# A change to a kernel

A Trainium2 kernel in raw Bass for eight cores. Each change is traced through the code before it is run; then its result is given, and at the end why.

## The inputs

The reference program's inputs, by name, type and shape, before any split over the cores:

~~~text
L0_attn_x: float32 [4, 1024, 256]
L0_attn_Wq: float32 [256, 256]
L0_attn_bq: float32 [256]
L0_attn_Wk: float32 [256, 256]
L0_attn_bk: float32 [256]
L0_attn_Wv: float32 [256, 256]
L0_attn_bv: float32 [256]
L0_attn_W1: float32 [256, 256]
L0_attn_b1: float32 [256]
L0_attn_W2: float32 [1024, 256]
L0_attn_b2: float32 [1024]
L0_attn_W3: float32 [256, 1024]
L0_attn_b3: float32 [256]
L0_ffn_Wq: float32 [256, 256]
L0_ffn_Wk: float32 [256, 256]
L0_ffn_Wv: float32 [256, 256]
L0_ffn_Wo: float32 [256, 256]
L0_ffn_g1: float32 [256]
L0_ffn_b1: float32 [256]
L0_ffn_g2: float32 [256]
L0_ffn_b2: float32 [256]
L0_ffn_Wg: float32 [256, 8]
L0_ffn_W1: float32 [8, 256, 128]
L0_ffn_W2: float32 [8, 128, 256]
~~~

## The kernel

This version passes the check below. Parts that the changes do not touch are left out, as marked.

~~~python
import math
from contextlib import ExitStack
import concourse.bass as bass
from concourse import mybir
ACT = mybir.ActivationFunctionType
ALU = mybir.AluOpType
AX = mybir.AxisListType
F32 = mybir.dt.float32
F32R = mybir.dt.float32r
BF16 = mybir.dt.bfloat16
U32 = mybir.dt.uint32
CORES = 8
P = 128
NB, S, D = 4, 1024, 256
HID = 1024
NH, DK = 16, 16
NE, EH = 8, 128
T = S // P
K = D // P
HALF = 512
C = S // HALF
TH = T // C
M2 = HID // P
LN_EPS = 1e-5
NORM_FLOOR = 1e-24
PARTS = 3
NPOS = 6
STACK = NPOS * DK
SHIFT_ROWS = 2
SLOTS = 4
VW = 32
QUARTER = HALF // 4
class LayerNorm:
    def __init__(self, sb, nc, name, mhalf, groups, once=None, twice=0):
        tiles, self.groups, self.mhalf = groups[-1].stop, groups, mhalf
        self.columns = [[0] * (g < (len(groups) if once is None else once)) + [1] * (g < twice)
                        for g in range(len(groups))]
        self.stats = sb(f"{name}_stats", [P, tiles, 6])
        self.mean_var = sb(f"{name}_mean_var", [P, tiles, 2])
        self.spread = sb(f"{name}_spread", [P, tiles, 2 if twice else 1])
# ... lines 41 to 47 left out
    def moments(self, dve, g):
# ... lines 49 to 53 left out
        tiles = slice(some.start, some.stop)
        for u in self.columns[g]:
            scale, add = ((1.0, LN_EPS), (1.0 + LN_EPS, LN_EPS * LN_EPS))[u]
# ... lines 57 to 59 left out
        some, columns = self.groups[g], self.columns[g]
        tiles, factors = slice(some.start, some.stop), slice(columns[0], columns[-1] + 1)
# ... lines 62 to 70 left out
def three_products(pe, out, w, m, first, last):
    pe.matmul(out, w[0], m[0], start=first, stop=False)
    pe.matmul(out, w[0], m[1], start=False, stop=False)
    return pe.matmul(out, w[1], m[0], start=False, stop=last)
def build(nc, a, out):
    with ExitStack() as ctx:
        def sb(name, shape, dt=F32):
            return ctx.enter_context(nc.sbuf_tensor(name, shape, dt))
        size = {F32: 4, F32R: 4, BF16: 2}
        def region(*layers):
            held, buffers = [], []
            for layer in layers:
                held.append(sum(math.prod(shape[1:]) * size[dt] for _, shape, dt in layer))
            for layer in layers[:-1]:
                with ExitStack() as layer_ctx:
                    buffers += [layer_ctx.enter_context(nc.sbuf_tensor(*buffer)) for buffer in layer]
            buffers += [sb(*buffer) for buffer in layers[-1]]
            if held[-1] < max(held):
                sb(f"{layers[-1][0][0]}_room", [P, (max(held) - held[-1]) // 4])
            return buffers
        def weight_pair(name, shape):
            hi = sb(f"{name}_hi", shape, F32R)
            lo, raw = region([(f"{name}_lo", shape, F32R)], [(f"{name}_raw", shape, F32)])
            return (hi, lo), raw
        def flat(buffer):
            return buffer[:, :, :].rearrange("p a b -> p (a b)")
        def semaphore(name):
            return nc.alloc_semaphore(name)
        ident = sb("ident", [P, P])
        mhalf = sb("minus_half", [P, 2 * T])
        (wqk, wqk_raw), (wv, wv_raw), (w1, w1_raw) = (weight_pair(n, [P, K, w])
                                                      for n, w in (("wqk", 2 * D), ("wv", D), ("w1", D)))
        uqk, uv, uo = wqk, wv, w1
# ... lines 104 to 106 left out
        w3_hi, o_rows = region([("w3_hi", [P, M2, D], F32R)], [("o_rows", [P, TH, D], F32)])
# ... lines 108 to 113 left out
        y_rows = x_in[:, TH:T, :]
        tok = sb("tok", [P, T, D])
        qk, *u2 = region([("qk", [P, T, 2 * D], F32)], [(f"u2_{n}", [P, NE, D], F32R) for n in ("hi", "lo")])
        xn = qk[:, T // 2:T, :].rearrange("p t (u d) -> p (t u) d", u=2)
# ... lines 118 to 125 stand in the diff
                                     [("rows_v", [P, T, D], F32), ("q_parts", [P, K * PARTS, HALF], BF16)])
        *wide, probs = region([(f"wide_{n}", [P, M2, HALF], F32R) for n in ("hi", "lo")],
                              [("probs", [P, 2 * T, HALF], F32)])
        hidden = wide
        oT = [sb(f"oT_{n}", [P, K, HALF], F32R) for n in ("hi", "lo")]
        xfT = oT
        *h1T, rest32, vh, o_out = region([(f"h1T_{n}", [P, K, HALF], F32R) for n in ("hi", "lo")],
                                         [("rest32", [P, K, HALF], F32), ("vh", [P, 2, T, VW], F32),
# ... lines 134 to 150 left out
        inv_sum = sb("inv_sum", [P, 2, TH])
        banks = ctx.enter_context(nc.psum_tensor("banks", [P, 8, HALF], F32))
        X, Y = 0, 4
# ... lines 154 to 157 left out
        gate = sb("gate", [P, TH, NE])
# ... lines 159 to 162 left out
        gap_exp = sb("gap_exp", [P, TH])
        gap_sum = sb("gap_sum", [P, TH])
        share = sb("share", [P, TH, 2])
# ... lines 166 to 174 stand in the diff
                   "W3T": (*w3, w3_raw), "Uqk": (*uqk, wqk_raw), "Uv": (*uv, wv_raw), "U1": (*u1, u1_raw),
                   "U2": (*u2, u2_raw), "Uo": (*uo, w1_raw)}
        loaded = {n: semaphore(f"{n}_loaded") for n in weights}
        turn = {n: i for i, n in enumerate(weights)}
        hi_cut, first_cut, later_cut = (semaphore(f"weights_{n}") for n in ("hi_cut", "first_cut", "later_cut"))
        def load_weights(sp, n):
            sp.dma_start(weights[n][2][:, :, :], a[n].rearrange("(k p) n -> p k n", p=P))\
                .then_inc(loaded[n], 16)
        def cut_weights_hi(act, n):
            hi, lo, raw = weights[n]
            act.wait_ge(loaded[n], 16)
            act.activation(hi[:, :, :], raw[:, :, :], ACT.Copy).then_inc(hi_cut, 1)
        def cut_weights_lo(eng, n):
            hi, lo, raw = weights[n]
# ... lines 189 to 191 left out
        def wait_weights(pe, n):
            if turn[n] == 0:
                pe.wait_ge(first_cut, 1)
            else:
                pe.wait_ge(later_cut, turn[n])
        ident_zeroed, ident_ready = semaphore("ident_zeroed"), semaphore("ident_ready")
# ... lines 198 to 208 left out
        xT_ready, xT_hi, xT_lo = (semaphore(f"xT_{n}") for n in ("ready", "hi", "lo"))
# ... lines 210 to 214 left out
        qkT_ready, qkT_hi, qkT_lo = (semaphore(f"qkT_{n}") for n in ("ready", "hi", "lo"))
        tile_ready, f32_done = semaphore("tile_ready"), semaphore("f32_done")
        hi_done, lo_done = semaphore("hi_done"), semaphore("lo_done")
        o_ready, den_inverted, o_done = semaphore("o_ready"), semaphore("den_inverted"), semaphore("o_done")
# ... lines 219 to 225 stand in the diff
        unit_ready = semaphore("unit_ready")
        av_ready, av_copied, vh_ready = semaphore("av_ready"), semaphore("av_copied"), semaphore("vh_ready")
        q_loaded = [semaphore(f"q_loaded{n}") for n in range(SLOTS)]
        k_loaded = [semaphore(f"k_loaded{n}") for n in range(SLOTS)]
        shift_loaded = [semaphore(f"shift_loaded{n}") for n in range(SLOTS)]
        max_ready, max_read = semaphore("max_ready"), semaphore("max_read")
        neg_hi_done = semaphore("neg_hi_done")
        st_ready, exp_done, pv_done = semaphore("st_ready"), semaphore("exp_done"), semaphore("pv_done")
        o_copied = semaphore("o_copied")
# ... lines 235 to 249 stand in the diff
        CUT_H2 = [2 * T + K, 2 * T + 2 * K + M2]
        CUT_A = 2 * (T + K + M2)
# ... lines 252 to 259 left out
        UNITS = ((1, 0, 0, 2), (1, 1, 0, 3), (0, 0, 0, 0), (0, 1, 0, 1), (1, 0, 1, 2), (1, 1, 1, 3))
        EARLY_UNITS = 4
        AV_BANK = (4, 5, 0, 1)
        unit_stored = [semaphore(f"unit_stored{n}") for n in range(len(UNITS))]
        def unit_parts(n):
# ... lines 265 to 271 stand in the diff
        def transposed_step(j):
            return TH + 1 if j == 0 else step_base(j - 1) + (2 if j - 1 < NH - 2 else 1)
# ... lines 274 to 277 left out
        def _(sp):
            def store_unit(n):
# ... lines 280 to 284 left out
                sp.wait_ge(part3_done, n + 1)
                for first, many, src in zip((0, 3, 5), (3, 2, 1), sources):
                    sp.dma_start((q_dram, k_dram)[which][P * m:P * m + P, first:first + many,
                                                         HALF * c:HALF * c + HALF], src).then_inc(unit_stored[n], 16)
            def load_stack(stack, rows, sems, j):
                sp.dma_start(stack[0:STACK, j % SLOTS, :], rows[DK * j:DK * j + DK, :, :]
                             .rearrange("r a s -> (r a) s")).then_inc(sems[j % SLOTS], 16)
            def load_shift(j):
                sp.wait_ge(max_read, transposed_step(j))
                for row, src in ((STACK, neg_hi), (STACK + 1, neg_lo)):
                    sp.dma_start(q_stack[row:row + 1, j % SLOTS, :].rearrange("o (t p) -> o t p", p=P),
                                 src[:, j % 2, :]).then_inc(shift_loaded[j % SLOTS], 16)
            for g, two in enumerate(pairs):
                sp.dma_start(x_in[:, two.start:two.stop, :], xb[:, two.start:two.stop, :]).then_inc(x_loaded[g], 16)
            load_weights(sp, "WqkT")
            for dst, src in ((bqk_row[:, 0:D], a["bq"]), (bqk_row[:, D:2 * D], a["bk"]), (bv_row[:, 0, :], a["bv"]),
                             (bv_row[:, 1, :], a["bv"])):
                sp.dma_start(dst, src.to_broadcast([P, D])).then_inc(consts, 16)
            load_weights(sp, "WvT")
            sp.dma_start(b3_row[:, :], a["b3"].to_broadcast([P, D])).then_inc(consts, 16)
            for dst, src in ((b1_col, "b1"), (b2_col, "b2"), *((col[n], f"f{n}") for n in col)):
                sp.dma_start(dst[:, :], a[src]).then_inc(consts, 16)
            sp.dma_start(wg[:, :, :], a["Ug"].rearrange("(k p) n -> p k n", p=P)).then_inc(consts, 16)
            for n in ("W1T", "W2T", "W3T"):
                load_weights(sp, n)
            sp.wait_ge(v_ready, T // 2)
            for n in ("Uqk", "Uv", "U1"):
                load_weights(sp, n)
            sp.wait_ge(qkT_ready, 4 * K)
            load_weights(sp, "U2")
            sp.wait_ge(tile_ready, CUT_H1[1] + K)
# ... lines 316 to 318 left out
            sp.wait_ge(unit_stored[2], 3 * 16)
            sp.wait_ge(tile_ready, CUT_A)
# ... lines 321 to 323 left out
            for n in (0, 4):
                sp.wait_ge(unit_stored[n], 3 * 16)
            for j in range(SLOTS):
                load_stack(k_stack, k_dram, k_loaded, j)
                if j == 1:
                    store_unit(5)
            for n in (1, 3, 5):
# ... lines 331 to 336 stand in the diff
                    sp.wait_ge(st_ready, T * (j + 1))
                    load_stack(q_stack, q_dram, q_loaded, j + SLOTS)
                    load_stack(k_stack, k_dram, k_loaded, j + SLOTS)
            for t in range(TH):
                sp.wait_ge(out_done, t + 1)
                sp.dma_start(outb[:, t, :], y_rows[:, t, :]).then_inc(out_stored, 16)
            sp.wait_ge(out_stored, 16 * TH)
        @block.gpsimd
        def _(pool):
            pool.memset(mhalf[:, :], -0.5).then_inc(ident_zeroed, 1)
            pool.memset(ident[:, :], 0.0).then_inc(ident_zeroed, 1)
            pool.wait_ge(ident_zeroed, 2)
            pool.affine_select(out=ident[:, :], in_=ident[:, :], compare_op=ALU.not_equal, fill=1.0, base=0,
                               pattern=[[-1, P]], channel_multiplier=1).then_inc(ident_ready, 1)
# ... lines 351 to 355 left out
            pool.iota(lane[:, :, :], [[0, TH], [1, NE]], base=0, channel_multiplier=0,
                      allow_small_or_imprecise_dtypes=True).then_inc(prepared, 1)
# ... lines 358 to 363 left out
            for n in range(T // 4, T // 2):
                two = slice(2 * n, 2 * n + 2)
                pool.wait_ge(v_hi, n + 1)
                pool.tensor_tensor(v[1][:, two, 0:D], v32[:, n % 2, :, :], v[0][:, two, 0:D].bitcast(F32),
                                   ALU.subtract).then_inc(v_lo_rest, 1)
# ... lines 369 to 376 left out
            pool.memset(k_stack[STACK:STACK + SHIFT_ROWS, :, :], 1.0).then_inc(prepared, 1)
            pool.wait_ge(prepared, 2)
            pool.memset(vh[:, :, :, :], 1.0).then_inc(prepared, 1)
# ... lines 380 to 389 left out
            cut_weights_lo(pool, "Uo")
            def head_values(j):
                if j >= 2:
                    pool.wait_ge(pv_done, 4 * (j - 1))
# ... lines 394 to 416 stand in the diff
        def _(act):
            def cut_hi(n, hi):
                act.wait_ge(f32_done, n + 1)
                act.activation(hi, f32[:, n % 2, :], ACT.Copy).then_inc(hi_done, 1)
            def make(n, bank, func, **kw):
# ... lines 422 to 425 left out
                act.activation(f32[:, n % 2, :], banks[:, bank, :], func, **kw).then_inc(f32_done, 1)
# ... lines 427 to 432 left out
            def values_hi(n):
                act.wait_ge(v_biased, n + 1)
                act.activation(v[0][:, 2 * n:2 * n + 2, 0:D], v32[:, n % 2, :, :], ACT.Copy).then_inc(v_hi, 1)
            def qk_transposed_hi(tiles):
                for n in tiles:
                    which, c, k = 1 - n // (C * K), n // K % 2, n % K
                    act.wait_ge(qkT_ready, n + 1)
                    act.activation((qT, kT)[which][0][:, k, HALF * c:HALF * c + HALF], banks[:, Y + n % 4, :],
                                   ACT.Copy).then_inc(qkT_hi, 1)
# ... lines 442 to 451 left out
            def o_transposed_hi(c):
                for k in range(K):
                    act.wait_ge(oT_ready, K * c + k + 1)
                    act.activation(oT[0][:, k, :], banks[:, Y + k, :], ACT.Copy).then_inc(oT_hi, 1)
# ... lines 456 to 507 left out
            def first_part(n):
                which, m, c, bank = UNITS[n]
                act.wait_ge(unit_ready, n + 1)
                act.activation(unit_parts(n)[:, 0, :], banks[:, bank, :], ACT.Copy,
                               scale=1.0 if which else DK ** -0.5).then_inc(part1_done, 1)
            def second_part(n):
                act.wait_ge(rest_done, n + 1)
                act.activation(unit_parts(n)[:, 1, :], rest32[:, n % 2, :], ACT.Copy).then_inc(part2_done, 1)
# ... lines 516 to 541 left out
            def copy_o(j):
# ... lines 543 to 545 left out
                act.activation(o_out[:, j % 2, :], banks[:, PV + j % 2, 0:QUARTER], ACT.Copy).then_inc(o_copied, 1)
            def attention_hi(k):
                act.wait_ge(aoT_ready, k + 1)
                act.activation(aoT[0][:, k, :], banks[:, k, :], ACT.Copy).then_inc(aoT_hi, 1)
            for j in range(NH):
                for kt in range(T):
# ... lines 552 to 560 stand in the diff
                               scale=col["g2"][:, k:k + 1]).then_inc(xf_done, 1)
# ... lines 562 to 580 stand in the diff
                dve.wait_ge(hi_done, n + 1)
                dve.tensor_tensor(lo, f32[:, n % 2, :], hi.bitcast(F32), ALU.subtract).then_inc(lo_done, 1)
# ... lines 583 to 585 left out
            def attention_rows(c):
                for t in halves[c]:
                    bank = banks[:, (Y, X)[c] + t % 4, :]
                    dve.wait_ge(o_ready, t + 1)
                    dve.reciprocal(rden[:, t:t + 1], bank[:, D:D + 1]).then_inc(den_inverted, 1)
# ... lines 591 to 593 left out
            def o_transposed_lo(c):
                for k in range(K):
                    dve.wait_ge(oT_hi, K * c + k + 1)
                    dve.tensor_tensor(oT[1][:, k, :], banks[:, Y + k, :], oT[0][:, k, :].bitcast(F32),
                                      ALU.subtract).then_inc(oT_lo, 1)
            def values_biased(n):
# ... lines 600 to 602 left out
                dve.tensor_tensor(v32[:, n % 2, :, :], banks[:, X + n, :].rearrange("p (u d) -> p u d", u=2),
                                  bv_row[:, :, :], ALU.add).then_inc(v_biased, 1)
            def values_lo(n):
                two = slice(2 * n, 2 * n + 2)
                dve.wait_ge(v_hi, n + 1)
                dve.tensor_tensor(v[1][:, two, 0:D], v32[:, n % 2, :, :], v[0][:, two, 0:D].bitcast(F32),
                                  ALU.subtract).then_inc(v_lo, 1)
# ... lines 610 to 614 left out
            def qk_transposed_lo(n):
# ... lines 616 to 619 left out
                dve.tensor_tensor(dst[1][:, k, half], banks[:, Y + n % 4, :], dst[0][:, k, half].bitcast(F32),
                                  ALU.subtract).then_inc(qkT_lo, 1)
# ... lines 622 to 628 left out
            def first_residual(g):
# ... lines 630 to 632 left out
                for t in pairs[g]:
                    dve.wait_ge(h3_normed, t + 1)
                    dve.tensor_tensor(tok[:, t, :], tok[:, t, :], x_in[:, t, :], ALU.add).then_inc(x1_done, 1)
# ... lines 636 to 647 left out
            def unit_rest(n):
                which, m, c, bank = UNITS[n]
# ... lines 650 to 741 left out
            for t in range(TH):
                ln_z.normalise(dve, t, z[:, t, :], tok[:, t, :]).then_inc(z_done, 1)
# ... lines 744 to 747 left out
            def negated_maxima(j):
# ... lines 749 to 751 left out
                if j >= 2:
                    dve.wait_ge(shift_loaded[(j - 2) % SLOTS], 32 * ((j - 2) // SLOTS + 1))
                dve.tensor_scalar(neg_hi[:, j % 2, :], turned, -1.0, None, ALU.mult).then_inc(neg_hi_done, 1)
                dve.wait_ge(neg_hi_done, j + 1)
                dve.scalar_tensor_tensor(out=neg_lo[:, j % 2, :], in0=turned, scalar=-1.0, in1=neg_hi[:, j % 2, :],
                                         op0=ALU.mult, op1=ALU.subtract).then_inc(max_read, 1)
            def divide_head(j):
# ... lines 759 to 764 stand in the diff
                    .then_inc(o_divided, 1)
            def attention_lo(k):
# ... lines 767 to 772 stand in the diff
            for q in range(TH):
                tile_maximum(1, q, TH + 1 + q + 1)
            for j in range(NH):
                base, more = step_base(j), j + 2 < NH
                if more:
# ... lines 778 to 800 stand in the diff
                ln_m.wait_roots(dve, g)
                for t in some:
                    ln_m.normalise(dve, t, m_rows[:, t, :], z[:, t, :]).then_inc(m_normed, 1)
            for k in range(K):
                dve.wait_ge(xf_hi, k + 1)
                dve.tensor_tensor(xfT[1][:, k, :], xf32[:, k, :], xfT[0][:, k, :].bitcast(F32), ALU.subtract)\
                    .then_inc(xf_lo, 1)
            def after(step):
# ... lines 809 to 814 stand in the diff
            for t in range(TH):
                step(dve.max(top[:, t, :], gate[:, t, :]))
            after(5)
            step(dve.tensor_tensor(gap[:, :], top[:, :, 1], top[:, :, 0], ALU.subtract))
            for t in range(TH):
# ... lines 820 to 825 stand in the diff
            step(dve.reciprocal(share[:, :, 0], gap_sum[:, :]))
            after(13)
            step(dve.tensor_tensor(share[:, :, 1], gap_exp[:, :], share[:, :, 0], ALU.mult))
            for u in range(2):
                step(dve.tensor_tensor(picked[:, u, :, :], lane[:, :, :],
                                       top_lane[:, :, u:u + 1].to_broadcast([P, TH, NE]), ALU.is_equal))
            after(16)
            for u in range(2):
                step(dve.tensor_tensor(weighted[:, u, :, :], picked[:, u, :, :],
# ... lines 835 to 860 stand in the diff
                ln_o.wait_roots(dve, t)
                ln_o.normalise(dve, t, y_rows[:, t, :], y_rows[:, t, :]).then_inc(y_normed, 1)
                dve.wait_ge(y_normed, t + 1)
                dve.tensor_tensor(y_rows[:, t, :], y_rows[:, t, :], tok[:, t, :], ALU.add).then_inc(out_done, 1)
# ... lines 865 to 870 left out
        def _(pe):
# ... lines 872 to 906 left out
            def attend(c):
                for t in halves[c]:
                    bank, q = banks[:, (Y, X)[c] + t % 4, 0:D + 2], t % TH
# ... lines 910 to 956 left out
            def mlp_out(c, tiles):
                wait_weights(pe, "W3T")
                for t in tiles:
                    bank, q = banks[:, (X, Y)[c] + t % 4, 0:D], t % TH
# ... lines 961 to 1013 left out
            transpose_o(1)
            mlp_out(0, (0, 1))
# ... lines 1016 to 1022 stand in the diff
            def attention_input(c):
                for q in range(TH):
                    t = TH * c + q
                    if c == 1 and q >= 2:
                        fill(Y, FILL_ROWS[q - 2])
# ... lines 1028 to 1035 left out
            def project_unit(n):
                which, m, c, bank = UNITS[n]
# ... lines 1038 to 1071 left out
            def max_tile(j, q, step):
                slot = j % SLOTS
                if q == 0:
                    pe.wait_ge(q_loaded[slot], 16 * (j // SLOTS + 1))
                    pe.wait_ge(k_loaded[slot], 16 * (j // SLOTS + 1))
# ... lines 1077 to 1089 left out
            def transposed_scores(j, kt):
                n, slot, rows = T * j + kt, j % SLOTS, STACK + SHIFT_ROWS
                if kt == 0:
                    pe.wait_ge(shift_loaded[slot], 32 * (j // SLOTS + 1))
# ... lines 1094 to 1097 left out
            def weigh_values(j, kt):
                pe.wait_ge(exp_done, T * j + kt + 1)
                if kt == 0:
                    pe.wait_ge(vh_ready, j + 1)
                    if j >= 2:
                        pe.wait_ge(o_divided, j - 1)
                for u in range(4):
                    mm = pe.matmul(banks[VW * u:VW * u + VW, PV + j % 2, 0:QUARTER], vh[:, j % 2, kt, :],
                                   probs[:, (T * j + kt) % (2 * T), QUARTER * u:QUARTER * u + QUARTER],
                                   start=kt == 0, stop=kt == T - 1)
                if kt % 2 == 1:
                    mm.then_inc(pv_done, 1)
            def transpose_head(j):
# ... lines 1111 to 1116 stand in the diff
                mm.then_inc(aoT_ready, 1)
            fill(PV + 1, FILL_LOADS)
            for q in range(TH):
                max_tile(0, q, q + 1)
                fill(PV + 1, FILL_MAXIMA)
# ... lines 1122 to 1125 left out
            pe.wait_ge(prepared, 3)
            for j in range(NH):
                base, more = step_base(j), j + 2 < NH
                for kt in range(T):
# ... lines 1130 to 1134 left out
                    if more and kt >= 2 and kt % 2 == 0:
                        max_tile(j + 2, kt // 2, base + 2 + kt // 2)
                    if kt >= LAG and kt % 2 == 1:
                        weigh_values(j, kt - LAG)
                        weigh_values(j, kt - LAG + 1)
                    elif j > 0 and kt == 1:
                        weigh_values(j - 1, T - 2)
# ... lines 1142 to 1170 stand in the diff
                    mm = pe.matmul(banks[:, GATE_BANK, NE * t:NE * t + NE], xf32[:, k, P * t:P * t + P], wg[:, k, :],
# ... lines 1172 to 1225 stand in the diff
    f = {n.removeprefix("L0_ffn_"): np.asarray(v) for n, v in inputs.items() if n.startswith("L0_ffn_")}
    arrays = {"WqkT": np.concatenate([a["Wq"].T, a["Wk"].T], axis=1)}
    arrays |= {f"W{n}T": a[f"W{n}"].T for n in "v123"}
    arrays |= {n: a[n].reshape(1, -1) for n in ("bq", "bk", "bv", "b3")}
    arrays |= {n: a[n].reshape(-1, P).T for n in ("b1", "b2")}
    arrays |= {"Uqk": np.concatenate([f["Wq"], f["Wk"]], axis=1), "Uv": f["Wv"], "Uo": f["Wo"], "Ug": f["Wg"]}
# ... lines 1232 to 1245 left out
    for core in range(CORES):
# ... lines 1247 to 1251 left out
~~~

## The check

Each version is built for the chip and then run in the instruction-level simulator with its race detector on. The run must end, and the outputs must be finite and agree with the reference within bounds. A version can fail by a data race, a semaphore race, a deadlock, NaN or inf, wrong values, a read of memory that it has not written, or a refusal by the build. The simulator fills memory that was never written with NaN and refuses most reads of bytes that still belong to an earlier tile.

## Change 1, to the kernel above

~~~diff
--- before.py
+++ after.py
@@ -118,8 +118,8 @@
         u2_raw = xn
         (xT, u1_raw) = weight_pair("xT", [P, K, S])
         u1 = xT
-        *qT, k_parts, lifted = region([(f"qT_{n}", [P, K, S], F32R) for n in ("hi", "lo")],
-                                      [("k_parts", [P, K * PARTS, S], BF16)], [("lifted", [P, NE, HALF], F32)])
+        *qT, k_parts, moe_part = region([(f"qT_{n}", [P, K, S], F32R) for n in ("hi", "lo")],
+                                      [("k_parts", [P, K * PARTS, S], BF16)], [("moe_part", [P, 2, 2, D], F32)])
         kT = [sb(f"kT_{n}", [P, K, S], F32R) for n in ("hi", "lo")]
         axT = kT
         *v, rows_v, q_parts = region([(f"v_{n}", [P, T, D + 2], F32R) for n in ("hi", "lo")],
@@ -166,9 +166,7 @@
         picked = sb("picked", [P, 2, TH, NE])
         weighted = sb("weighted", [P, 2, TH, NE])
         cw = sb("cw", [P, TH, NE])
-        cw_pair = sb("cw_pair", [P, TH, 2 * NE], F32R)
-        cwT = flat(uv[0])[0:2 * NE, 0:HALF]
-        spread32, spread = (flat(w)[0:2 * NE, :].rearrange("r (e p) -> r e p", e=NE) for w in (wqk_raw, uqk[1]))
+        wo_last = wqk_raw
         q_dram = nc.dram_tensor("q_rows", [D, NPOS, HALF], BF16).ap()
         k_dram = nc.dram_tensor("k_rows", [D, NPOS, S], BF16).ap()
         weights = {"WqkT": (*wqk, wqk_raw), "WvT": (*wv, wv_raw), "W1T": (*w1, w1_raw), "W2T": (*w2, w2_raw),
@@ -219,7 +217,9 @@
         oT_ready, oT_hi, oT_lo = (semaphore(f"oT_{n}") for n in ("ready", "hi", "lo"))
         h3_ready, h3_biased, h3_normed = semaphore("h3_ready"), semaphore("h3_biased"), semaphore("h3_normed")
         x1_done = semaphore("x1_done")
-        prepared, spread_set = semaphore("buffers_prepared"), semaphore("spread_set")
+        prepared, rows_zeroed = semaphore("buffers_prepared"), semaphore("last_rows_zeroed")
+        wo_last_loaded, last_ready = semaphore("wo_last_loaded"), semaphore("last_heads_ready")
+        wo_added, last_added = semaphore("wo_added"), semaphore("last_heads_added")
         a_normed, z_done = semaphore("a_normed"), semaphore("z_done")
         part1_done, rest_done = semaphore("part1_done"), semaphore("rest_done")
         part2_done, part3_done = semaphore("part2_done"), semaphore("part3_done")
@@ -235,15 +235,12 @@
         o_turned, inv_done, o_divided = semaphore("o_turned"), semaphore("inv_done"), semaphore("o_divided")
         aoT_ready = semaphore("aoT_ready")
         aoT_hi, aoT_lo = semaphore("aoT_hi"), semaphore("aoT_lo")
-        wo_ready, x2_done, m_normed = semaphore("wo_ready"), semaphore("x2_done"), semaphore("m_normed")
+        wo_ready, m_normed = semaphore("wo_ready"), semaphore("m_normed")
         xfT_ready, xf_done, xf_hi, xf_lo = (semaphore(f"xf_{n}") for n in ("ready", "done", "hi", "lo"))
         gate_ready, choose, gap_exp_done = semaphore("gate_ready"), semaphore("choose"), semaphore("gap_exp_done")
-        cw_hi, cw_lo = semaphore("cw_hi"), semaphore("cw_lo")
-        cwT_ready, cwT_copied, cw_spread = semaphore("cwT_ready"), semaphore("cwT_copied"), semaphore("cw_spread")
-        up_ready, up_lifted, up_weighed = semaphore("up_ready"), semaphore("up_lifted"), semaphore("up_weighed")
-        up_hi = semaphore("up_hi")
-        up_lo = [semaphore(f"up_lo{n}") for n in range(2)]
-        down_ready, y_done, y_normed = semaphore("down_ready"), semaphore("y_done"), semaphore("y_normed")
+        up_ready, up_hi, up_lo = semaphore("up_ready"), semaphore("up_hi"), semaphore("up_lo")
+        down_ready, y_summed, y_normed = semaphore("down_ready"), semaphore("y_summed"), semaphore("y_normed")
+        part_scaled, part_added = semaphore("part_scaled"), semaphore("part_added")
         out_done, out_stored = semaphore("out_done"), semaphore("out_stored")
         CUT_P = [0, T]
         CUT_H1 = [2 * T, 2 * T + K + M2]
@@ -265,7 +262,12 @@
             which, m, c, _ = UNITS[n]
             return (q_parts, k_parts)[which][:, PARTS * m:PARTS * m + PARTS, HALF * c:HALF * c + HALF]
         ST, PV, LAG = 4, 6, 3
-        WIDE_BANK, CW_BANK, GATE_BANK, CWT_BANK = 2, (0, 1, 6), 6, 7
+        DIRECT = 2
+        WO_BANK, LAST_BANK = 2, ((0, 1, 0, 1), (4, 5, 6, 3))
+        GATE_BANK, UP_BANK, DOWN_BANK, FINAL_BANK = 6, (7, 0, 1), (2, 4), (7, 0, 1, 4)
+        def last_out(n, t):
+            column = D * (t // 2) if n == 0 else 0
+            return banks[:, LAST_BANK[n][t], column:column + D]
         HEAD0 = 2 * TH + 1
         def step_base(j):
             return HEAD0 + (TH + 1) * j
@@ -331,6 +333,11 @@
                 sp.wait_ge(unit_stored[n], 3 * 16)
             load_shift(0)
             for j in range(NH):
+                if j == SLOTS:
+                    for u in range(TH):
+                        sp.dma_start(wo_last[VW * u:VW * u + DK, :, 0:D],
+                                     a["Uo"][D - DIRECT * DK:D, :].rearrange("(n r) d -> r n d", n=DIRECT))\
+                            .then_inc(wo_last_loaded, 16)
                 if j + 1 < NH:
                     load_shift(j + 1)
                 if j + SLOTS < NH:
@@ -394,23 +401,18 @@
                 pool.tensor_copy(vh[:, j % 2, :, 0:DK], rows_v[:, :, DK * j:DK * j + DK]).then_inc(vh_ready, 1)
             pool.wait_ge(av_copied, T // 2)
             pool.wait_ge(prepared, 3)
+            pool.memset(o_rows[:, :, D - DIRECT * DK:D], 0.0).then_inc(rows_zeroed, 1)
             for j in range(NH):
                 head_values(j)
-            pool.wait_ge(vh_ready, NH)
-            pool.memset(spread32[:, :, :], 0.0).then_inc(spread_set, 1)
-            for n in range(2):
-                pool.wait_ge(spread_set, n + 1)
-                pool.affine_select(out=spread32[:, :, :], in_=spread32[:, :, :], compare_op=ALU.not_equal, fill=1.0,
-                                   base=-NE * n, pattern=[[-1, NE], [0, P]], channel_multiplier=1)\
-                    .then_inc(spread_set, 1)
-            pool.wait_ge(spread_set, 3)
-            pool.tensor_copy(spread[:, :, :], spread32[:, :, :]).then_inc(spread_set, 1)
             for g in range(len(own_pairs)):
                 ln_m.roots(pool, g)
-            for e in range(0, NE, 2):
-                pool.wait_ge(up_hi, e + 1)
-                pool.tensor_tensor(hidden[1][:, e, :], lifted[:, e, :], hidden[0][:, e, :].bitcast(F32), ALU.subtract)\
-                    .then_inc(up_lo[0], 1)
+            late = slice(TH // 2, TH)
+            for e in range(NE - 1):
+                pool.wait_ge(part_scaled, 2 * (e + 1))
+                if e > 0:
+                    pool.wait_ge(part_added, e)
+                pool.tensor_tensor(y_rows[:, late, :], moe_part[:, e % 2, :, :], (y_rows if e else z)[:, late, :],
+                                   ALU.add).then_inc(part_added, 1)
             for t in range(TH):
                 ln_o.roots(pool, t)
         @block.scalar
@@ -552,9 +554,9 @@
                     exponential(j, kt)
                     if kt == LAG and j > 0:
                         copy_o(j - 1)
+                    if (j, kt) in ((NH - 2, 4), (NH - 1, 1)):
+                        attention_hi(j - (NH - 2))
             copy_o(NH - 1)
-            attention_hi(0)
-            attention_hi(1)
             for k in range(K):
                 act.wait_ge(xfT_ready, k + 1)
                 act.activation(xf32[:, k, :], banks[:, k, :], ACT.Identity, bias=col["b2"][:, k:k + 1],
@@ -562,19 +564,25 @@
             for k in range(K):
                 act.wait_ge(xf_done, k + 1)
                 act.activation(xfT[0][:, k, :], xf32[:, k, :], ACT.Copy).then_inc(xf_hi, 1)
-            def lift(e):
+            def expert_hi(e):
                 act.wait_ge(up_ready, e + 1)
-                act.activation(lifted[:, e, :], banks[:, WIDE_BANK + e % 4, :], ACT.Relu).then_inc(up_lifted, 1)
+                act.activation(hidden[0][:, e, :], banks[:, UP_BANK[e % 3], :], ACT.Relu).then_inc(up_hi, 1)
+            def expert_scaled(e):
+                act.wait_ge(down_ready, 2 * (e + 1))
+                if e >= 2:
+                    act.wait_ge(part_added, e - 1)
+                for u in range(2):
+                    act.activation(moe_part[:, e % 2, u, :], banks[:, DOWN_BANK[e % 2] + 1, D * u:D * u + D], ACT.Copy,
+                                   scale=cw[:, 2 + u, e:e + 1]).then_inc(part_scaled, 1)
             act.wait_ge(choose, 6)
             act.activation(gap_exp[:, :], gap[:, :], ACT.Exp).then_inc(gap_exp_done, 1)
+            for e in range(3):
+                expert_hi(e)
             act.wait_ge(choose, 19)
-            act.activation(cw_pair[:, :, 0:NE], cw[:, :, :], ACT.Copy).then_inc(cw_hi, 1)
-            for n in range(NE + 4):
-                if n < NE:
-                    lift(n)
-                if n >= 4:
-                    act.wait_ge(up_weighed, n - 3)
-                    act.activation(hidden[0][:, n - 4, :], lifted[:, n - 4, :], ACT.Copy).then_inc(up_hi, 1)
+            for e in range(NE - 1):
+                expert_scaled(e)
+                if e + 3 < NE:
+                    expert_hi(e + 3)
         @block.vector
         def _(dve):
             def cut_lo(n, hi, lo):
@@ -759,6 +767,8 @@
                 turned = banks[:, PV + j % 2, QUARTER:QUARTER + P].rearrange("p (u r) -> p u r", u=TH)
                 dve.wait_ge(o_turned, j + 1)
                 dve.reciprocal(inv_sum[:, j % 2, :], turned[:, :, DK]).then_inc(inv_done, 1)
+                if j >= NH - DIRECT:
+                    return
                 dve.wait_ge(inv_done, j + 1)
                 dve.tensor_tensor(o_rows[:, :, DK * j:DK * j + DK], turned[:, :, 0:DK],
                                   inv_sum[:, j % 2, :].unsqueeze(2).to_broadcast([P, TH, DK]), ALU.mult)\
@@ -767,6 +777,13 @@
                 dve.wait_ge(aoT_hi, k + 1)
                 dve.tensor_tensor(aoT[1][:, k, :], banks[:, k, :], aoT[0][:, k, :].bitcast(F32), ALU.subtract)\
                     .then_inc(aoT_lo, 1)
+            def add_wo(k, two):
+                rows = z[:, 2 * two:2 * two + 2, :]
+                dve.wait_ge(wo_ready, 2 * k + two + 1)
+                if k > 0:
+                    dve.wait_ge(wo_added, two + 1)
+                dve.tensor_tensor(rows, banks[:, WO_BANK + two, :].rearrange("p (t d) -> p t d", t=2), rows, ALU.add)\
+                    .then_inc(wo_added, 1)
             for q in range(TH):
                 tile_maximum(0, q, q + 1)
             negated_maxima(0)
@@ -778,23 +795,36 @@
                     tile_maximum(j + 2, 0, base + 1)
                 if j + 1 < NH:
                     negated_maxima(j + 1)
+                if j >= NH - 2:
+                    attention_lo(j - (NH - 2))
+                if j == NH - 1:
+                    add_wo(0, 1)
+                    add_wo(1, 0)
                 if more:
                     for q in range(1, TH - 1):
                         tile_maximum(j + 2, q, base + 2 + q)
                 if j > 0:
                     divide_head(j - 1)
+                if j == NH - 2:
+                    dve.wait_ge(z_done, TH)
+                    add_wo(0, 0)
                 if more:
                     tile_maximum(j + 2, TH - 1, base + 1 + TH)
-            attention_lo(0)
+            def last_head_row(n, t):
+                dve.wait_ge(inv_done, NH - DIRECT + n + 1)
+                dve.wait_ge(last_ready, TH if n == 0 else TH + t + 1)
+                dve.wait_ge(*((wo_added, K + t // 2 + 1), (last_added, t + 1))[n])
+                dve.scalar_tensor_tensor(out=z[:, t, :], in0=last_out(n, t),
+                                         scalar=inv_sum[:, n, t:t + 1], in1=z[:, t, :], op0=ALU.mult, op1=ALU.add)\
+                    .then_inc(last_added, 1)
+            add_wo(1, 1)
+            for t in range(TH):
+                last_head_row(0, t)
             divide_head(NH - 1)
-            attention_lo(1)
-            dve.wait_ge(z_done, TH)
             for g, some in enumerate(own_pairs):
                 for t in some:
-                    dve.wait_ge(wo_ready, t + 1)
-                    dve.tensor_tensor(z[:, t, :], banks[:, WIDE_BANK + t, 0:D], z[:, t, :], ALU.add)\
-                        .then_inc(x2_done, 1)
-                    dve.wait_ge(x2_done, t + 1)
+                    last_head_row(1, t)
+                    dve.wait_ge(last_added, TH + t + 1)
                     ln_m.tile_stats(dve, t, z[:, t, :])
                 ln_m.moments(dve, g)
             for g, some in enumerate(own_pairs):
@@ -809,6 +839,11 @@
                 dve.wait_ge(choose, step)
             def step(instruction):
                 instruction.then_inc(choose, 1)
+            def expert_lo(e):
+                dve.wait_ge(up_hi, e + 1)
+                dve.scalar_tensor_tensor(out=hidden[1][:, e, :], in0=banks[:, UP_BANK[e % 3], :], scalar=0.0,
+                                         in1=hidden[0][:, e, :].bitcast(F32), op0=ALU.max, op1=ALU.subtract)\
+                    .then_inc(up_lo, 1)
             dve.wait_ge(gate_ready, 1)
             step(dve.tensor_copy(gate[:, :, :], banks[:, GATE_BANK, 0:TH * NE].rearrange("p (t e) -> p t e", e=NE)))
             after(1)
@@ -820,6 +855,7 @@
                 step(dve.max_index(top_at[:, t, :], top[:, t, :], gate[:, t, :]))
             after(10)
             step(dve.tensor_copy(top_lane[:, :, :], top_at[:, :, 0:2]))
+            expert_lo(0)
             dve.wait_ge(gap_exp_done, 1)
             step(dve.tensor_scalar(gap_sum[:, :], gap_exp[:, :], 1.0, None, ALU.add))
             after(12)
@@ -835,26 +871,26 @@
                                        share[:, :, u:u + 1].to_broadcast([P, TH, NE]), ALU.mult))
             after(18)
             step(dve.tensor_tensor(cw[:, :, :], weighted[:, 0, :, :], weighted[:, 1, :, :], ALU.add))
-            dve.wait_ge(cw_hi, 1)
-            dve.tensor_tensor(cw_pair[:, :, NE:2 * NE], cw[:, :, :], cw_pair[:, :, 0:NE].bitcast(F32), ALU.subtract)\
-                .then_inc(cw_lo, 1)
-            dve.wait_ge(cwT_ready, 1)
-            dve.tensor_copy(cwT[:, :], banks[0:2 * NE, CWT_BANK, :]).then_inc(cwT_copied, 1)
-            def hidden_lo(e):
-                dve.wait_ge(up_hi, e + 1)
-                dve.tensor_tensor(hidden[1][:, e, :], lifted[:, e, :], hidden[0][:, e, :].bitcast(F32), ALU.subtract)\
-                    .then_inc(up_lo[1], 1)
-            for e in range(NE):
-                dve.wait_ge(up_lifted, e + 1)
-                dve.wait_ge(cw_spread, e + 1)
-                dve.tensor_tensor(lifted[:, e, :], lifted[:, e, :], banks[:, CW_BANK[e % 3], :], ALU.mult).then_inc(up_weighed, 1)
-                if e >= 2 and e % 2 == 0:
-                    hidden_lo(e - 1)
-            hidden_lo(NE - 1)
+            after(19)
+            def expert_row(e, t, bank, column, ready):
+                dve.wait_ge(down_ready, ready)
+                if e > 0:
+                    dve.wait_ge(y_summed, 2 * (e - 1) + min(t, 1) + 1)
+                if t >= 2:
+                    dve.wait_ge(part_added, e)
+                dve.scalar_tensor_tensor(out=y_rows[:, t, :], in0=banks[:, bank, column:column + D],
+                                         scalar=cw[:, t, e:e + 1], in1=(y_rows if e else z)[:, t, :],
+                                         op0=ALU.mult, op1=ALU.add).then_inc(y_summed, 1)
+            expert_lo(1)
+            expert_lo(2)
+            for e in range(NE - 1):
+                for t in range(2):
+                    expert_row(e, t, DOWN_BANK[e % 2], D * t, 2 * e + 1)
+                if e + 3 < NE:
+                    expert_lo(e + 3)
             def output_moments(t):
-                dve.wait_ge(down_ready, t + 1)
-                dve.tensor_tensor(y_rows[:, t, :], banks[:, WIDE_BANK + t, 0:D], z[:, t, :], ALU.add).then_inc(y_done, 1)
-                dve.wait_ge(y_done, t + 1)
+                expert_row(NE - 1, t, FINAL_BANK[t], 0, 2 * (NE - 1) + t + 1)
+                dve.wait_ge(y_summed, 2 * (NE - 1) + t + 1)
                 ln_o.tile_stats(dve, t, y_rows[:, t, :])
                 ln_o.moments(dve, t)
             def output_rows(t):
@@ -1016,7 +1052,7 @@
             hidden_1(1)
             mlp_out(0, (2, 3))
             hidden_2(1)
-            FILL_ROWS, FILL_LOADS, FILL_MAXIMA = (8, 3), 38, 3
+            FILL_ROWS, FILL_LOADS, FILL_MAXIMA, FILL_TAIL = (8, 3), 38, 3, (14, 3, 5)
             def fill(bank, many):
                 for _ in range(many):
                     pe.matmul(banks[:, bank, :], uqk[0][:, 0, 0:P], uqk[0][:, 1, :], start=True, stop=True)
@@ -1111,6 +1147,22 @@
                 pe.wait_ge(o_copied, j + 1)
                 pe.transpose(banks[:, PV + j % 2, QUARTER:QUARTER + P], o_out[:, j % 2, :], ident[:, :])\
                     .then_inc(o_turned, 1)
+            def last_head(n):
+                pe.wait_ge(wo_last_loaded, 16 * TH)
+                for u in range(TH):
+                    if n == 0 and u >= 2:
+                        pe.wait_ge(last_ready, u - 1)
+                    pe.matmul(last_out(n, u), o_out[VW * u:VW * u + DK, n, :], wo_last[VW * u:VW * u + DK, n, 0:D],
+                              start=True, stop=True).then_inc(last_ready, 1)
+            def wo_rows(k, two):
+                pe.wait_ge(aoT_lo, k + 1)
+                if k > 0:
+                    pe.wait_ge(wo_added, two + 1)
+                for t in (2 * two, 2 * two + 1):
+                    mm = three_products(pe, banks[:, WO_BANK + two, D * (t % 2):D * (t % 2) + D],
+                                        [w[:, k, P * t:P * t + P] for w in aoT], [m[:, k, :] for m in uo],
+                                        True, True)
+                mm.then_inc(wo_ready, 1)
             def transpose_o_rows(k):
                 for u in range(TH):
                     mm = pe.transpose(banks[:, k, P * u:P * u + P], o_rows[:, u, P * k:P * k + P], ident[:, :])
@@ -1142,29 +1194,41 @@
                         weigh_values(j - 1, T - 1)
                     if kt == T - 3 and j > 0:
                         transpose_head(j - 1)
-                    if kt == T - 1 and j == NH - 1:
+                    if (j, kt) == (NH - 2, LAG):
                         pe.wait_ge(max_read, transposed_step(NH - 1))
-                        pe.wait_ge(o_divided, NH // K)
                         transpose_o_rows(0)
+                    if (j, kt) == (NH - 2, T - 1):
+                        wait_weights(pe, "Uo")
+                        wo_rows(0, 0)
+                    if (j, kt) == (NH - 1, 0):
+                        pe.wait_ge(rows_zeroed, 1)
+                        pe.wait_ge(o_divided, NH - DIRECT)
+                        transpose_o_rows(1)
+                    if (j, kt) == (NH - 1, 1):
+                        wo_rows(0, 1)
+                    if (j, kt) == (NH - 1, 4):
+                        wo_rows(1, 0)
+                    if (j, kt) == (NH - 1, 6):
+                        wo_rows(1, 1)
+                    if (j, kt) == (NH - 1, T - 1):
+                        last_head(0)
             for kt in range(T - 2, T):
                 weigh_values(NH - 1, kt)
             transpose_head(NH - 1)
-            pe.wait_ge(o_divided, NH)
-            transpose_o_rows(1)
-            wait_weights(pe, "Uo")
             pe.wait_ge(exp_done, NH * T)
-            pe.wait_ge(aoT_lo, K)
-            for t in range(TH):
-                for k in range(K):
-                    mm = three_products(pe, banks[:, WIDE_BANK + t, 0:D], [w[:, k, P * t:P * t + P] for w in aoT],
-                                        [m[:, k, :] for m in uo], k == 0, k == K - 1)
-                mm.then_inc(wo_ready, 1)
+            pe.wait_ge(inv_done, NH - 1)
+            pe.wait_ge(wo_added, 2 * K)
+            last_head(1)
+            fill(WO_BANK, FILL_TAIL[0])
             for q in range(TH):
+                if q == 2:
+                    fill(WO_BANK, FILL_TAIL[1])
                 pe.wait_ge(m_normed, q + 1)
                 for k in range(K):
                     mm = pe.transpose(banks[:, k, P * q:P * q + P], m_rows[:, q, P * k:P * k + P], ident[:, :])
                     if q == TH - 1:
                         mm.then_inc(xfT_ready, 1)
+            fill(WO_BANK, FILL_TAIL[2])
             pe.wait_ge(xf_done, K)
             for t in range(TH):
                 for k in range(K):
@@ -1172,54 +1236,32 @@
                                    start=k == 0, stop=k == K - 1)
             mm.then_inc(gate_ready, 1)
             def expert_up(e):
-                if e < 4:
-                    pe.wait_ge(x2_done, e + 1)
-                else:
-                    pe.wait_ge(up_lifted, e - 3)
+                if e >= 3:
+                    pe.wait_ge(up_lo, e - 2)
                 for k in range(K):
-                    mm = three_products(pe, banks[:, WIDE_BANK + e % 4, :], [w[:, k, EH * e:EH * e + EH] for w in u1],
+                    mm = three_products(pe, banks[:, UP_BANK[e % 3], :], [w[:, k, EH * e:EH * e + EH] for w in u1],
                                         [m[:, k, :] for m in xfT], k == 0, k == K - 1)
                 mm.then_inc(up_ready, 1)
-            pe.wait_ge(spread_set, 4)
-            def spread_weights(e):
-                if e >= 3:
-                    pe.wait_ge(up_weighed, e - 2)
-                pe.matmul(banks[:, CW_BANK[e % 3], :], spread[:, e, :], cwT[:, :], start=True, stop=True)\
-                    .then_inc(cw_spread, 1)
+            def expert_down(e):
+                pe.wait_ge(up_lo, e + 1)
+                if e >= 2:
+                    pe.wait_ge(y_summed, 2 * (e - 1))
+                    pe.wait_ge(part_scaled, 2 * (e - 1))
+                for t in range(TH):
+                    bank, column = ((DOWN_BANK[e % 2] + t // 2, D * (t % 2)), (FINAL_BANK[t], 0))[e == NE - 1]
+                    mm = three_products(pe, banks[:, bank, column:column + D], [h[:, e, P * t:P * t + P] for h in hidden],
+                                        [w[:, e, :] for w in u2], True, True)
+                    if t % 2 == 1 or e == NE - 1:
+                        mm.then_inc(down_ready, 1)
             wait_weights(pe, "U1")
             pe.wait_ge(xf_lo, K)
             for e in range(3):
                 expert_up(e)
-            pe.wait_ge(cw_lo, 1)
-            for t in range(TH):
-                mm = pe.transpose(banks[0:2 * NE, CWT_BANK, P * t:P * t + P], cw_pair[:, t, :].bitcast(F32), ident[:, :])
-            mm.then_inc(cwT_ready, 1)
-            expert_up(3)
-            expert_up(4)
-            pe.wait_ge(cwT_copied, 1)
-            for e in range(3):
-                spread_weights(e)
-            for e in range(5, NE):
-                expert_up(e)
-                spread_weights(e - 2)
-            for e in range(NE - 2, NE):
-                spread_weights(e)
-            LAST = 4
             wait_weights(pe, "U2")
-            pe.wait_ge(up_lifted, NE)
-            def expert_down(e, t):
-                return three_products(pe, banks[:, WIDE_BANK + t, 0:D], [h[:, e, P * t:P * t + P] for h in hidden],
-                                      [w[:, e, :] for w in u2], e == 0, e == NE - 1)
-            for e in range(NE - LAST):
-                pe.wait_ge(up_lo[e % 2], e // 2 + 1)
-                for t in range(TH):
-                    expert_down(e, t)
-            for e in range(NE - LAST, NE):
-                pe.wait_ge(up_lo[e % 2], e // 2 + 1)
-            for t in range(TH):
-                for e in range(NE - LAST, NE):
-                    mm = expert_down(e, t)
-                mm.then_inc(down_ready, 1)
+            for e in range(NE):
+                expert_down(e)
+                if e + 3 < NE:
+                    expert_up(e + 3)
 def layout(inputs):
     import numpy as np
     a = {n.removeprefix("L0_attn_"): np.asarray(v) for n, v in inputs.items() if n.startswith("L0_attn_")}
~~~

### Trace

Step 1. Hunks in order.
- `lifted` (16384 B) becomes `moe_part` (4096 B) in the qT/k_parts region.
- `cw_pair`, `cwT` and `spread` go; `wo_last = wqk_raw` comes.
- Semaphores are replaced.
- Bank constants: WO 2/3, LAST (0,1,0,1)/(4,5,6,3), GATE 6, UP (7,0,1), DOWN (2,4), FINAL (7,0,1,4); `last_out`.
- SP loads `wo_last` at j == 4.
- Pool zeroes columns 224:256 of `o_rows` and accumulates late rows.
- ACT: `attention_hi` moves into the loop; `expert_hi`, `expert_scaled`.
- DVE: `divide_head` returns early for heads 14 and 15; `add_wo`, `last_head_row`, `expert_lo`, `expert_row`.
- PE: output projection inside heads 14 and 15, `last_head`, fills, new expert loop.

Step 2. Space. `region` pads its last layer to the maximum held (16384 B), so `moe_part` changes no total. of the other buffers, `cw_pair` goes.

Step 3. `wo_last` shares bytes with `uqk[1]`. Is that low part still read? SP reaches j == 4 after `wait_ge(st_ready, T * (j + 1))` at j = 3. PE issued the unit projections before those scores, and matmuls complete in program order. `fill` reads only `uqk[0]`. Four DMAs write partitions 32u..32u+15, [16,2,256], from Uo rows 224:256; PE waits for 64 = 16·TH. Index n = 0 is head 14, n = 1 is head 15, matching `o_out[:, j % 2]`.

Step 4. `o_rows` lies over `w3_hi`, and Pool now writes it earlier than the first division. The memset follows `av_copied >= 4`. Those values need the input of every token, which needs `mlp_out(1)`, so the W3 reads have ended. The exact value-projection lines are left out. PE waits `rows_zeroed` and `o_divided >= 14` before `transpose_o_rows(1)`, and the divisions write columns below 224 only. The k = 1 block therefore has zeros for the last two heads.

Step 5. The wait `o_divided >= 8` before `transpose_o_rows(0)` is removed. At (14,3) PE has already passed `weigh_values(13, …)`, which waits `o_divided >= 12`. Heads 0..7 are complete. Bank 0 is free of maxima by `max_read >= 80`.

Step 6. Deadlock in head 14? ACT runs exponential(14,4), then `attention_hi(0)`; its input was issued at PE (14,3). DVE runs `attention_lo(0)`, then `divide_head(13)`, whose transpose is PE (14,5) and waits only `copy_o(13)` at ACT (14,3). PE (14,7) gets `aoT_lo >= 1` and gives `wo_ready` 1; DVE adds it, `wo_added` 1. All weight cuts precede the head loops: the printed loops and tails hold none, so `wait_weights(pe, "Uo")` can be met there.

Step 7. Head 15. PE (15,0) needs `o_divided` 14, done at DVE j = 14. ACT (15,1) gives `aoT_hi` 2, DVE gives `aoT_lo` 2. PE (15,1) writes bank 3, `wo_ready` 2; DVE adds, `wo_added` 2. PE (15,4) needs `aoT_lo` 2 and `wo_added` 1, gives 3; DVE adds, 3. PE (15,5) turns head 14. PE (15,6) needs `wo_added` 2, gives 4; DVE adds after its loop, 4. Missing `o_divided` increments: `weigh_values(15)` wants 14, the total. No cycle. `aoT` is now written during heads 14 and 15; its allocation line is left out, so an overlay with a live buffer cannot be judged.

Step 8. `last_head(0)` at (15,7). `aoT_lo >= 2` was passed at (15,4), freeing banks 0 and 1. Row tiles 0,1,2,3 go to banks 0,1,0,1. Two row tiles in one bank at once would collide, as the Trainium skill's page "PSUM — Partial Sum Buffer" says. For u = 2 PE waits `last_ready >= 1`, for u = 3 `>= 2`, so each bank's earlier writer has completed. The second start clears bits, not finished data. `o_out[:, 0]` was copied before `transpose_head(14)` and is not rewritten.

Step 9. `last_head(1)` uses four separate banks. Banks 4 and 5: `exp_done >= 128`. Bank 6: `inv_done >= 15`. Bank 3: `wo_added >= 4`. `o_copied` 16 was passed in `transpose_head(15)`.

Step 10. `last_head_row`. For n = 0 it waits `last_ready` 4, `inv_done` 15, `wo_added` 3 or 4. For n = 1: `last_ready` 5+t, `inv_done` 16, `last_added` t+1. `inv_sum[:, n, t]` belongs to heads 14 and 15. Only in0 is in PSUM. The sum in z equals the old one in full. Statistics wait `last_added` 5+t. `m_normed` comes after all, so PE may rewrite banks 0 and 1, then gate bank 6.

Step 11. Choose counts: 1, 2–5, 6, 7–10, 11, 12, 13, 14, 15–16, 17–18, 19. ACT and DVE both wait 19 before using `cw`. `expert_lo(0)` between 11 and 12 needs `up_hi` 1; ACT gets there after choose 6, and PE after `xf_lo`. No cycle.

Step 12. Up banks 7,0,1. `expert_up(3)` waits `up_lo >= 1`, which implies the ACT read as well; `expert_up(7)` waits 5, expert 4's bank 0. `max(bank, 0) - hi` matches the Relu part. `hidden` overlays `probs`; `up_ready` from PE follows every `probs` read.

Step 13. Down. e = 0: banks 2 and 3, `down_ready` 1 and 2. e = 2 waits `y_summed >= 2` and `part_scaled >= 2`, expert 0 drained. e = 7 waits 12 and 12, so expert 5's bank 4 is free; `up_lo >= 8` frees 7,0,1. Its four increments give 15..18, and `expert_row(7, t)` waits 14+t+1.

Step 14. Accumulation. `moe_part[:, e % 2]` is rewritten at e = 2 after `part_added >= 1`; at e = 6 after 5. Pool at e waits `part_scaled` 2(e+1) and its own `part_added` e. DVE at e = 1 waits `y_summed` 1 and 2 for rows 0 and 1; at e = 7 rows 2 and 3 wait `part_added >= 7`. z enters once, at e = 0. Pool touches rows 2:4, SBUF only.

Step 15. Loop liveness. PE down(0) needs `up_lo` 1; ACT scaled(0) then hi(3); DVE rows(0) then lo(3); PE down(3) needs `up_lo` 4. Middle trip e = 3: scaled(3) needs `part_added` 2 from Pool's e = 1. Last: scaled(6) needs 5. Each dependency points to an earlier trip or an earlier place.

Step 16. The printed lines show no fault. The riskiest new access is the pair of row tiles in banks 0 and 1, closed by `pe.wait_ge(last_ready, u - 1)`. Remaining doubt rests on the hidden `aoT` placement and on small 16-row matmuls. The forecast is that this version passes.

Verdict before the run: it passes the check (chance of passing: 80 in 100).

### Result

The version passed the check. It also gave the right result on a Trainium2 chip.

## Why change 1 passed

A near version failed with a data race:

~~~text
PsumBankConflict: PSUM bank conflict (core 0): PE WRITE(banks) and the earlier PE WRITE(banks) both use PSUM bank 0, partitions 0-31, and nothing orders them: the earlier instruction is PE instruction #1795 and engine PE is only synchronized with PE instructions through #1769. PSUM collision: two Tensor Engine matmuls from different row tiles (stationary operands at SBUF partitions 0 and 64, tiling mode 32x128) write the same PSUM bank quadrant (partitions 0-127 and 0-127) without ordering. The PE array runs different row tiles of one tiling mode concurrently; on trn2 this is NRT error 1004 (PSUM_COLLISION) at 4 or more fp32 columns per matmul and silently wrong sums at 1-2 columns.
[cut]
~~~

From that version to this one (the hunks that bear on the fault; one other is left out):

~~~diff
--- before.py
+++ after.py
@@ -264,6 +264,9 @@
         ST, PV, LAG = 4, 6, 3
         DIRECT = 2
-        WO_BANK, LAST_BANK = 2, (0, 4)
+        WO_BANK, LAST_BANK = 2, ((0, 1, 0, 1), (4, 5, 6, 3))
         GATE_BANK, UP_BANK, DOWN_BANK, FINAL_BANK = 6, (7, 0, 1), (2, 4), (7, 0, 1, 4)
+        def last_out(n, t):
+            column = D * (t // 2) if n == 0 else 0
+            return banks[:, LAST_BANK[n][t], column:column + D]
         HEAD0 = 2 * TH + 1
         def step_base(j):
@@ -810,7 +813,7 @@
             def last_head_row(n, t):
                 dve.wait_ge(inv_done, NH - DIRECT + n + 1)
-                dve.wait_ge(last_ready, n + 1)
+                dve.wait_ge(last_ready, TH if n == 0 else TH + t + 1)
                 dve.wait_ge(*((wo_added, K + t // 2 + 1), (last_added, t + 1))[n])
-                dve.scalar_tensor_tensor(out=z[:, t, :], in0=banks[:, LAST_BANK[n] + t % 2, D * (t // 2):D * (t // 2) + D],
+                dve.scalar_tensor_tensor(out=z[:, t, :], in0=last_out(n, t),
                                          scalar=inv_sum[:, n, t:t + 1], in1=z[:, t, :], op0=ALU.mult, op1=ALU.add)\
                     .then_inc(last_added, 1)
@@ -1148,8 +1151,8 @@
                 pe.wait_ge(wo_last_loaded, 16 * TH)
                 for u in range(TH):
-                    mm = pe.matmul(banks[:, LAST_BANK[n] + u % 2, D * (u // 2):D * (u // 2) + D],
-                                   o_out[VW * u:VW * u + DK, n, :], wo_last[VW * u:VW * u + DK, n, 0:D],
-                                   start=True, stop=True)
-                mm.then_inc(last_ready, 1)
+                    if n == 0 and u >= 2:
+                        pe.wait_ge(last_ready, u - 1)
+                    pe.matmul(last_out(n, u), o_out[VW * u:VW * u + DK, n, :], wo_last[VW * u:VW * u + DK, n, 0:D],
+                              start=True, stop=True).then_inc(last_ready, 1)
             def wo_rows(k, two):
                 pe.wait_ge(aoT_lo, k + 1)
@@ -1214,10 +1217,11 @@
             transpose_head(NH - 1)
             pe.wait_ge(exp_done, NH * T)
+            pe.wait_ge(inv_done, NH - 1)
+            pe.wait_ge(wo_added, 2 * K)
             last_head(1)
-            pe.wait_ge(inv_done, NH - 1)
-            fill(GATE_BANK, FILL_TAIL[0])
+            fill(WO_BANK, FILL_TAIL[0])
             for q in range(TH):
                 if q == 2:
-                    fill(GATE_BANK, FILL_TAIL[1])
+                    fill(WO_BANK, FILL_TAIL[1])
                 pe.wait_ge(m_normed, q + 1)
                 for k in range(K):
~~~

The place most likely to break is `last_head`. Its stationary operands start at partitions 0, 32, 64 and 96, so they are four row tiles of the PE array. The near version used `LAST_BANK = (0, 4)` with `u % 2`. For n = 0 that puts u = 0 and u = 2 in bank 0 with no wait between them.

The message reports bank 0 and stationary operands at partitions 0 and 64. That is this pair: `VW * u` is 0 and 64 for u = 0 and 2, and n = 1 used banks 4 and 5. It says PE was synchronized only through #1769, while the earlier write is #1795. Different columns do not help, because the collision is per bank and quadrant.

The deciding rule is in the message and in the Trainium skill's PSUM page: different row tiles may not access one bank at the same time. Queue order does not prevent this.

The passing version keeps banks 0, 1, 0, 1 for n = 0. It increments `last_ready` on every matmul and adds `pe.wait_ge(last_ready, u - 1)` for u = 2 and 3.

For n = 1 it gives each tile its own bank, `(4, 5, 6, 3)`. Banks 6 and 3 are freed first by `pe.wait_ge(inv_done, NH - 1)` and `pe.wait_ge(wo_added, 2 * K)`, now placed before `last_head(1)`. The reader's thresholds become `TH if n == 0 else TH + t + 1`, which match the eight increments.

The trace in hindsight. Step 8 decided it: it named the row-tile collision and the `last_ready` wait that closes it. Step 9 covers the four separate banks of n = 1. The recounted values hold: 80, 128, `last_ready` 4 and 5+t, `down_ready` 15 to 18. 

Steps 4 and 7 rested partly on left-out lines, and step 6 inferred where the weight cuts stand. The pass shows no fault in the simulator from the `aoT` placement. The correct chip result settles the doubt about the 16-row matmuls for this kernel.

To carry over. When a change issues matmuls whose stationary operands start in different 32-partition groups, list the PSUM bank of each; two such row tiles of one tiling mode in one bank and quadrant need a completion wait or an explicit drain between them, or separate banks, even with disjoint columns.
